# A change to a kernel

A Trainium2 kernel in raw Bass. Each change is traced through the code before it is run; then its result is given, and at the end why.

## The inputs

From the reference program:

~~~python
kernel_name = 'mk_xattn_ffn_d1_seqx_r8_256f14'
~~~

The reference program's inputs, by name, type and shape:

~~~text
x: float32 [8, 128, 256]
ctx_2048: float32 [8, 128, 256]
mask_BxS2_bk0: bool [8, 128]
L0_ffn_wa: float32 [256, 16]
L0_ffn_rg: float32 [16, 256, 128]
L0_ffn_rgb: float32 [16, 128]
L0_ffn_rw1: float32 [16, 256, 128]
L0_ffn_rb1: float32 [16, 128]
L0_ffn_rw2: float32 [16, 128, 256]
L0_ffn_rb2: float32 [16, 256]
L0_ffn_sg: float32 [2, 256, 128]
L0_ffn_sgb: float32 [2, 128]
L0_ffn_sw1: float32 [2, 256, 128]
L0_ffn_sb1: float32 [2, 128]
L0_ffn_sw2: float32 [2, 128, 256]
L0_ffn_sb2: float32 [2, 256]
~~~

## The kernel

This version passes the check below. Parts that the changes do not touch are left out, as marked.

~~~python
from contextlib import ExitStack
import concourse.bass as bass
from concourse import mybir
P = 128
F32 = mybir.dt.float32
U8 = mybir.dt.uint8
I32 = mybir.dt.int32
U32 = mybir.dt.uint32
BF16 = mybir.dt.bfloat16
ALU = mybir.AluOpType
ACT = mybir.ActivationFunctionType
AX = mybir.AxisListType
PE = mybir.EngineType.PE
DVE = mybir.EngineType.DVE
SP = mybir.EngineType.SP
EPS = 1e-5
SHUT = 2.0 ** 100
ALL_SHUT = -2.0 ** 96
def xattn_moe(nc, x, ctx_mem, mask, wa, rg, rgb, rw1, rb1, rw2, rb2, sg, sgb, sw1, sb1, sw2, sb2, out):
    T, S, D = x.shape
    E, _, F = rg.shape
    SH = sg.shape[0]
    EA = E + SH
    K = 2
    KC = D // P
    HALF = T * P // 2
    N = T * P
    TOKEN, FIRST, ROW = D, D + 1, D + 16
    GU = 2 * KC * F
    WIDTH = GU + 2 + D
    assert S == P and F == P and D == 2 * P and SH == 2 and E == 16 and T == 8
    XT = K * T - 1
    NT = E + XT
    LAST_LAG = 2
    WEIGHT_RING = 3
    OUT_RING = 8
    WEIGHTED = 2
    SLOT_RING = E
    NOWHERE = 2 * K * N
    GROUPS = ((0, 1), (1, 2), (2, 4), (4, 6), (6, 8))
    FIRST_TOGETHER = ((0, 2), (2, 5), (5, 8))
    SECOND_TOGETHER = ((0, 1), (1, 2), (2, 4), (4, 6), (6, 8))
    MARKS = N // P - 1
    HN_BANK, RANK_BANK = 4, 5
    LOGIT = 2 * P
    TURNED_PAIR_BANK = (6, 7, 0, 1)
    SHARED = ((0, 0), (1, 0), (0, 1), (1, 1))
    GATE_BANK = (6, 2, 0, 6)
    UP_BANK = (7, 3, 1, 7)
    SLOT_BANK = (4, 5)
    R_GATE_BANK = (2, 0)
    R_UP_BANK = (3, 1)
    R_DOWN_BANK = (6, 7)
    MEAN_BANK, BIAS_BANK = 5, 6
    DOWN_BANK = (4, 2, 3, 0)
    COMBINE_BANK = (5, 1)
    stack = ExitStack()
    with stack:
        def sb(name, shape, dt=F32):
            return stack.enter_context(nc.sbuf_tensor(name, shape, dt))
        def sem(name):
            return stack.enter_context(nc.semaphore(name))
        bank = [stack.enter_context(nc.psum_tensor(f"bank{i}", [P, 512], F32)) for i in range(8)]
        ident = sb("ident", [P, P])
        power = sb("power", [P, T])
        ones_row = sb("ones_row", [1, P], BF16)
        zeros = sb("zeros", [P, P])
        before = sb("before", [P, P], BF16)
        ones = sb("ones", [P, P], BF16)
        ones_f = sb("ones_f", [P, P])
        expert_no = sb("expert_no", [P, K, E])
        base_f = sb("base_f", [1, T + 1, E])
        base_row = sb("base_row", [1, T + 1, E], BF16)
        mark = sb("mark", [P, E, MARKS])
        base_of = sb("base_of", [P, E])
        extra_no = sb("extra_no", [P, XT, E])
# ... lines 77 to 82 left out
        shut_row = sb("shut_row", [1, T, P + 1], BF16)
        wa_sb = sb("wa_sb", [P, KC, E])
        wa_c = sb("wa_c", [P, KC, E])
        bias_rows = sb("bias_rows", [2 * EA, F])
        bias_t = sb("bias_t", [P, 2 * EA])
        b2_rows = sb("b2_rows", [EA, D])
        stats = sb("stats", [P, T, 6])
        mean_var = sb("mean_var", [P, T, 2])
        var_eps = sb("var_eps", [P, T])
        scale1 = sb("scale1", [P, T])
        top = sb("top", [P, 2])
        prob_inv = sb("prob_inv", [P, T])
        xc = sb("xc", [P, T, D])
# ... lines 96 to 100 left out
        acc = sb("acc", [P, T, D])
# ... lines 102 to 119 left out
        sigmoid = sb("sigmoid", [P, K, T])
        gate_sum = sb("gate_sum", [P, T])
        gate_inv = sb("gate_inv", [P, T])
        share = sb("share", [P, K, T])
        part = sb("part", [P, K, T, E])
        combine = sb("combine", [P, T, EA])
        combine_t = sb("combine_t", [EA, N])
        share_diag = sb("share_diag", [P, WEIGHTED, K, P])
        ends = sb("ends", [P, E])
        passed_mark = sb("passed_mark", [P, E, MARKS])
        extras = sb("extras", [P, E])
        extras_end = sb("extras_end", [P, E])
        extras_start = sb("extras_start", [P, E])
        to_start = sb("to_start", [P, E])
# ... lines 134 to 163 left out
        picked = slots_flat[:, 0:K * T * D].rearrange("p (t k d) -> p t k d", t=T, k=K)
        slots_dram = nc.dram_tensor("slots_dram", [E * N, ROW], F32).ap()
        results_dram = nc.dram_tensor("results_dram", [K * N, D], F32).ap()
# ... lines 167 to 179 left out
        combine_ones_made = sem("combine_ones_made")
# ... lines 181 to 184 left out
        small_in = sem("small_in")
# ... lines 186 to 231 left out
        hn_added = sem("hn_added")
# ... lines 233 to 235 left out
        best_scaled_made = sem("best_scaled_made")
        gate_exp = sem("gate_exp")
        gate_step = sem("gate_step")
        diag_made = sem("diag_made")
        weighted_made = sem("weighted_made")
        combine_made = sem("combine_made")
        combine_turned = sem("combine_turned")
        combine_copied = sem("combine_copied")
        gate_made = sem("gate_made")
        up_made = sem("up_made")
        gelu_made = sem("gelu_made")
        y_made = sem("y_made")
        shared_made = sem("shared_made")
        down_added = sem("down_added")
        slots_read = [sem(f"slots_read{c}") for c in range(SLOT_RING)]
        slots_turned = sem("slots_turned")
        slots_copied = sem("slots_copied")
# ... lines 253 to 263 left out
        second_scaled = sem("second_scaled")
        first_added = sem("first_added")
        second_added = sem("second_added")
        block = stack.enter_context(nc.Block())
        def loaded(engine, values, most):
            _, regs = nc.values_load_multi_w_load_instructions(
                values, engines=(engine,), min_val=0, max_val=most,
                skip_runtime_bounds_check_because="made on the chip as a minimum, or within the rows of its expert")
            return regs
        def weights_of(c):
            return weights[:, c, :] if c < E else w_now[:, (c - E) % WEIGHT_RING, :]
        def group_of(t):
            return [a <= t < b for a, b in GROUPS].index(True)
        def read_back(engine, t):
            engine.dma_start(picked[:, t, :, :],
                             results_dram[K * t * P:K * (t + 1) * P, :].rearrange("(p k) d -> p k d", k=K)
                             ).then_inc(picked_in[t], 16)
        @block.sync
        def _(sp):
            def load_x(g):
                a, b = GROUPS[g]
                sp.dma_start(xs[:, a:b, :], x[a:b].rearrange("t p d -> p t d")).then_inc(x_in[g], 16)
# ... lines 286 to 301 left out
            for j in range(SH):
                sp.dma_start(wg[:, j, :, :], sg[j].rearrange("(c p) f -> p c f", p=P)).then_inc(w_in[j], 16)
                sp.dma_start(wu[:, j, :, :], sw1[j].rearrange("(c p) f -> p c f", p=P)).then_inc(w_in[j], 16)
                sp.dma_start(wd[:, j, :], sw2[j]).then_inc(w_in[j], 16)
            def load_pair(i):
                e = 2 * i
                for c in range(KC):
                    for half, src in enumerate((rg, rw1)):
                        o = (half * KC + c) * F
                        sp.dma_start(weights[:, e:e + 2, o:o + F],
                                     src[e:e + 2, c * P:(c + 1) * P, :].rearrange("e p f -> p e f")
                                     ).then_inc(routed_in[i], 16)
                sp.dma_start(weights[:, e:e + 2, GU + 2:WIDTH],
                             rw2[e:e + 2].rearrange("e f d -> f e d")).then_inc(routed_in[i], 16)
            load_pair(0)
            load_pair(1)
            sp.dma_start(b2_rows[0:E, :], rb2).then_inc(small_in, 16)
            sp.dma_start(b2_rows[E:EA, :], sb2).then_inc(small_in, 16)
            load_pair(2)
            load_pair(3)
            def read_first(a, b):
                for c in range(a, b):
                    sp.dma_start(slots_in[:, c, :], slots_dram[c * N:c * N + P, :]).then_inc(slots_read[c], 16)
            for t in range(T):
                sp.wait_ge(slots_sent[t], 16 * K)
            read_first(0, 6)
            load_pair(4)
            read_first(6, 10)
            load_pair(5)
            read_first(10, E)
            load_pair(6)
            load_pair(7)
            sp.wait_ge(extras_made, 2)
            first_row = loaded(SP, extra_row[0:1, :], (E - 1) * N + N - P)
            for j in range(XT):
                sp.wait_ge(r_out_sent[j % OUT_RING], 16 * (j // OUT_RING + 1))
                sp.dma_start(slots_in[:, j, :], slots_dram[bass.ds(first_row[j], P), :]).then_inc(slots_read[j], 16)
            for j in range(OUT_RING):
                sp.wait_ge(r_out_sent[j], 16 * len(range(j, NT, OUT_RING)))
            for t in range(0, T, 2):
                read_back(sp, t)
            for t in range(T):
                if t < T - WEIGHTED:
                    sp.wait_ge(second_added, t + 1)
                else:
                    sp.wait_ge(down_added, t + 1)
                sp.dma_start(out[t:t + 1].rearrange("t p d -> p t d"), acc[:, t:t + 1, :]).then_inc(out_done, 16)
            sp.wait_ge(out_done, 16 * T)
        @block.gpsimd
        def _(pool):
            pool.memset(ident[:, :], 0.0).then_inc(ident_made, 1)
            pool.memset(ones_row[:, :], 1.0).then_inc(ones_row_made, 1)
            pool.wait_ge(ident_made, 1)
# ... lines 355 to 362 left out
            pool.iota(base_f[:, :, :], pattern=[[0, T + 1], [N, E]], base=0, channel_multiplier=0,
                      allow_small_or_imprecise_dtypes=True).then_inc(base_f_made, 1)
            pool.memset(ones[:, :], 1.0).then_inc(ones_made, 1)
            pool.memset(ones_f[:, :], 1.0).then_inc(ones_f_made, 1)
# ... lines 367 to 371 left out
            pool.iota(expert_no[:, :, :], pattern=[[0, K], [1, E]], base=0, channel_multiplier=0,
                      allow_small_or_imprecise_dtypes=True).then_inc(expert_no_made, 1)
            def first_deviations(g):
                a, b = FIRST_TOGETHER[g]
                pool.wait_ge(aggr_made, b)
                pool.tensor_scalar(var_eps[:, a:b], mean_var[:, a:b, 1], EPS, float(D), ALU.add,
                                   ALU.mult).then_inc(var_eps_made, 1)
                pool.wait_ge(var_eps_made, g + 1)
                pool.tensor_tensor(scale1[:, a:b], var_eps[:, a:b], power[:, a:b], ALU.pow).then_inc(scale1_made, 1)
            def second_deviations(g):
                a, b = SECOND_TOGETHER[g]
                pool.wait_ge(aggr2_made, b)
                pool.tensor_scalar(var_eps2[:, a:b], mean_var2[:, a:b, 1], EPS, None, ALU.add).then_inc(var_eps2_made, 1)
                pool.wait_ge(var_eps2_made, g + 1)
                pool.tensor_tensor(rstd2[:, a:b], var_eps2[:, a:b], power[:, a:b], ALU.pow).then_inc(rstd2_made, 1)
            def send_row(t, k):
                if k == 0:
                    pool.wait_ge(slot_made, t + 1)
                    pool.wait_ge(hn_made, t + 1)
                pool.indirect_dma_start(
                    out=slots_dram[:, :], out_offset=bass.IndirectOffsetOnAxis(ap=slot[:, t, k:k + 1], axis=0),
                    in_=rows[:, t, :], in_offset=None).then_inc(slots_sent[t], 16)
            def send_rows(t):
                for k in range(K):
                    send_row(t, k)
# ... lines 397 to 408 left out
            pool.iota(extra_end[:, :], pattern=[[P, XT]], base=2 * P, channel_multiplier=0,
                      allow_small_or_imprecise_dtypes=True).then_inc(tables_made, 1)
            pool.iota(row_no[:, :], pattern=[[0, 1]], base=0, channel_multiplier=1,
                      allow_small_or_imprecise_dtypes=True).then_inc(tables_made, 1)
            pool.memset(combine[:, :, E:EA], 1.0).then_inc(combine_ones_made, 1)
            second_deviations(0)
            second_deviations(1)
# ... lines 416 to 430 left out
            def send_results(c):
                pool.wait_ge(r_out_copied, c + 1)
                pool.wait_ge(dest_made, c + 1)
                pool.indirect_dma_start(
                    out=results_dram[:, :], out_offset=bass.IndirectOffsetOnAxis(ap=dest[:, c:c + 1], axis=0),
                    in_=r_out[:, c % OUT_RING, :], in_offset=None, bounds_check=K * N - 1, oob_is_err=False
                ).then_inc(r_out_sent[c % OUT_RING], 16)
            for c in range(NT):
                send_results(c)
        @block.tensor
        def _(pe):
            def turn_inputs(t):
                a, _ = GROUPS[group_of(t)]
                if t == a:
# ... lines 445 to 451 left out
                for c in range(KC):
                    mm = pe.transpose(bank[t % 4][:, c * P:(c + 1) * P], xc[:, t, c * P:(c + 1) * P], ident[:, :])
                mm.then_inc(xm_turned, 1)
            def score(t):
                pe.wait_ge(xm_copied, t + 1)
                for c in range(KC):
                    pe.matmul(bank[t % 4][:, 0:P], xm_t[:, t % 4, c, :], xm_t[:, t % 4, KC + c, :],
                              start=(c == 0), stop=False, skip_group_check=True)
                pe.matmul(bank[t % 4][:, 0:P + 1], ones_row[:, :], shut_row[:, t, :],
                          start=False, stop=True, skip_group_check=True).then_inc(scores_made, 1)
            def turn_probs(t):
                pe.wait_ge(probs_made, t + 1)
                pe.transpose(bank[t % 4][:, 2 * P:3 * P], probs[:, t % 4, 0:P], ident[:, :]).then_inc(probs_turned, 1)
            def read_out(t):
                pe.wait_ge(probs_copied, t + 1)
                pe.matmul(bank[t % 4][:, 0:D], probs_t[:, t % 4, :], mem[:, t, :],
                          start=True, stop=True).then_inc(read_made, 1)
            def turn_h(t):
                pe.wait_ge(h_made, t + 1)
                if t:
                    pe.wait_ge(best_no_made, t)
                for c in range(KC):
                    mm = pe.transpose(bank[HN_BANK][:, c * P:(c + 1) * P], acc[:, t, c * P:(c + 1) * P], ident[:, :])
                mm.then_inc(h_turned, 1)
            def wa_means():
                pe.wait_ge(wa_in, 16)
                pe.wait_ge(ones_f_made, 1)
                for c in range(KC):
                    mm = pe.matmul(bank[MEAN_BANK][:, 0:E], ones_f[:, :], wa_sb[:, c, :],
                                   start=(c == 0), stop=(c == KC - 1))
                mm.then_inc(wa_mean_made, 1)
            def turn_biases():
                pe.wait_ge(bias_in, 64)
                pe.transpose(bank[BIAS_BANK][:, 0:2 * EA], bias_rows[:, :],
                             ident[0:2 * EA, 0:2 * EA]).then_inc(bias_turned, 1)
            def logits(t):
                pe.wait_ge(h_copied, t + 1)
                for c in range(KC):
                    mm = pe.matmul(bank[HN_BANK][:, LOGIT:LOGIT + E], h_t[:, t % 2, c, :], wa_c[:, c, :],
                                   start=(c == 0), stop=(c == KC - 1))
                mm.then_inc(logits_made, 1)
            def turn_hn(i):
                pe.wait_ge(hn_made, 2 * i + 2)
                if i >= 2:
                    pe.wait_ge(h_made, i + 3)
                for s in range(2):
                    for c in range(KC):
                        mm = pe.transpose(bank[TURNED_PAIR_BANK[i]][:, c * D + s * P:c * D + (s + 1) * P],
                                          rows[:, 2 * i + s, c * P:(c + 1) * P], ident[:, :])
                mm.then_inc(hn_turned, 1)
            def bases():
                pe.wait_ge(base_row_made, 1)
                pe.matmul(bank[RANK_BANK][:, 0:(T + 1) * E], ones_row[:, :],
                          base_row[:, :, :].rearrange("p t e -> p (t e)"), start=True, stop=False,
                          skip_group_check=True)
            def count(t):
                pe.wait_ge(slot_part_made, t + 1)
                return pe.matmul(bank[RANK_BANK][:, (t + 1) * E:(T + 1) * E], ones[:, :],
                                 either[:, t:t + 1, :].broadcast_to([P, T - t, E]),
                                 start=False, stop=True, skip_group_check=True)
            def ranks(t):
                if t:
                    count(t - 1)
                pe.wait_ge(either_made, t + 1)
                pe.matmul(bank[RANK_BANK][:, t * E:(t + 1) * E], before[:, :], either[:, t, :],
                          start=False, stop=True, skip_group_check=True).then_inc(ranks_made, 1)
            def shared_gate(i, c):
                e, h = SHARED[i]
                if c == 0:
                    pe.wait_ge(hn_copied, 2 * h + 2)
                    pe.wait_ge(w_in[e], 48)
                mm = pe.matmul(bank[GATE_BANK[i]][:, :], wg[:, e, c, :], hn_t[:, c, h * HALF:(h + 1) * HALF],
                               start=(c == 0), stop=(c == KC - 1))
                if c == KC - 1:
                    mm.then_inc(gate_made, 1)
            def shared_up(i, c):
                e, h = SHARED[i]
                mm = pe.matmul(bank[UP_BANK[i]][:, :], wu[:, e, c, :], hn_t[:, c, h * HALF:(h + 1) * HALF],
                               start=(c == 0), stop=(c == KC - 1))
                if c == KC - 1:
                    mm.then_inc(up_made, 1)
            def stay_warm(products):
                for i in range(products):
                    pe.matmul(bank[7][:, 0:P], zeros[:, :], zeros[:, :], start=True, stop=True)
# ... lines 536 to 632 left out
            def turn_slots(c):
                pe.wait_ge(slots_read[c % SLOT_RING], 16 * (c // SLOT_RING + 1))
                if c == 0:
                    pe.wait_ge(best_no_made, T)
                elif c == 1:
                    pe.wait_ge(ends_copied, 1)
                else:
                    pe.wait_ge(slots_copied, c - 1)
                for k in range(KC):
                    mm = pe.transpose(bank[SLOT_BANK[c % 2]][:, k * P:(k + 1) * P],
                                      slots_in[:, c % SLOT_RING, k * P:(k + 1) * P], ident[:, :])
                mm.then_inc(slots_turned, 1)
            def routed_gate(c):
                pe.wait_ge(slots_copied, c + 1)
                if c < E:
                    if c % 2 == 0:
                        pe.wait_ge(routed_in[c // 2], 80)
                else:
                    pe.wait_ge(w_now_made, c - E + 1)
                if c < 2:
                    pe.wait_ge(gelu_made, c + 2)
                else:
                    pe.wait_ge(r_gelu_made, c - 1)
                for k in range(KC):
                    mm = pe.matmul(bank[R_GATE_BANK[c % 2]][:, 0:P], weights_of(c)[:, k * F:(k + 1) * F],
                                   slots_t[:, c % 2, k, :], start=(k == 0), stop=(k == KC - 1))
                mm.then_inc(r_gate_made, 1)
            def routed_up(c):
                if c < 2:
                    pe.wait_ge(y_made, c + 2)
                else:
                    pe.wait_ge(r_yt_made, c - 1)
                for k in range(KC):
                    mm = pe.matmul(bank[R_UP_BANK[c % 2]][:, 0:P], weights_of(c)[:, (KC + k) * F:(KC + k + 1) * F],
                                   slots_t[:, c % 2, k, :], start=(k == 0), stop=(k == KC - 1))
                mm.then_inc(r_up_made, 1)
            def routed_down(c):
                pe.wait_ge(r_yt_made, c + 1)
                if c < 2:
                    pe.wait_ge(y_made, 4)
                else:
                    pe.wait_ge(r_out_copied, c - 1)
                pe.matmul(bank[R_DOWN_BANK[c % 2]][:, 0:D], r_yt[:, c % 2, :], weights_of(c)[:, GU + 2:WIDTH],
                          start=True, stop=True).then_inc(r_down_made, 1)
            for s in range(NT + LAST_LAG):
                if s < NT:
                    turn_slots(s)
                if 1 <= s < NT + 1:
                    routed_gate(s - 1)
                    routed_up(s - 1)
                if s >= LAST_LAG:
                    routed_down(s - LAST_LAG)
            def down_place(t):
                return bank[DOWN_BANK[t // 2]][:, (t % 2) * D:(t % 2 + 1) * D]
            def shared_down(t):
                for e in range(SH):
                    pe.matmul(down_place(t), y_t[:, e, t * P:(t + 1) * P], wd[:, e, :],
                              start=(e == 0 and t % 2 == 0), stop=False, skip_group_check=True)
            def shared_bias(t):
                mm = pe.matmul(down_place(t), combine_t[:, t * P:(t + 1) * P], b2_rows[:, :],
                               start=False, stop=True, skip_group_check=True)
                if t % 2 and t < T - WEIGHTED:
                    mm.then_inc(shared_made, 1)
            def weigh_results(t):
                pe.wait_ge(picked_in[t], 16)
                for k in range(K):
                    mm = pe.matmul(down_place(t), share_diag[:, t - (T - WEIGHTED), k, :], picked[:, t, k, :],
                                   start=False, stop=True, skip_group_check=True)
                if t % 2:
                    mm.then_inc(weighted_made, 1)
            pe.wait_ge(combine_made, 1)
            pe.wait_ge(slots_copied, NT)
            pe.wait_ge(r_yt_made, NT)
            pe.wait_ge(r_gelu_made, NT)
            for t in range(T):
                mm = pe.transpose(bank[COMBINE_BANK[t // 4]][0:EA, (t % 4) * P:(t % 4 + 1) * P], combine[:, t, :],
                                  ident[:, :])
            mm.then_inc(combine_turned, 1)
            shared_down(0)
            shared_down(1)
            pe.wait_ge(small_in, 32)
            pe.wait_ge(combine_copied, 2)
            shared_bias(0)
            shared_bias(1)
            for t in range(2, T, 2):
                shared_down(t)
                shared_down(t + 1)
                shared_bias(t)
                shared_bias(t + 1)
            pe.wait_ge(diag_made, WEIGHTED * K)
            for t in range(T - WEIGHTED, T):
                weigh_results(t)
        @block.scalar
        def _(act):
            for g, (a, b) in enumerate(GROUPS):
                act.dma_start(mem[:, a:b, :], ctx_mem[a:b].rearrange("t p d -> p t d")).then_inc(mem_in[g], 16)
            def copy_inputs(t):
                act.wait_ge(xm_turned, t + 1)
                act.copy(xm_t[:, t % 4, :, :].rearrange("p c s -> p (c s)"), bank[t % 4][:, :]).then_inc(xm_copied, 1)
            def exp_scores(t):
                act.wait_ge(max_made, t + 1)
                scale = scale1[:, t:t + 1] if t < 2 else 1.0
                act.activation(probs[:, t % 4, :], bank[t % 4][:, 0:P + 1], ACT.Exp, bias=neg_max[:, t:t + 1],
                               scale=scale, accum_out=prob_sum[:, t:t + 1]).then_inc(probs_made, 1)
            def copy_probs(t):
                act.wait_ge(probs_turned, t + 1)
                act.copy(probs_t[:, t % 4, :], bank[t % 4][:, 2 * P:3 * P]).then_inc(probs_copied, 1)
            def copy_h(t):
                act.wait_ge(h_turned, t + 1)
                act.copy(h_t[:, t % 2, :, :].rearrange("p c s -> p (c s)"),
                         bank[HN_BANK][:, 0:D]).then_inc(h_copied, 1)
            def normalise(t):
                act.wait_ge(shift2_made, [a <= t < b for a, b in SECOND_TOGETHER].index(True) + 1)
                act.activation(rows[:, t, 0:D], acc[:, t, :], ACT.Identity, bias=shift2[:, t:t + 1],
                               scale=rstd2[:, t:t + 1]).then_inc(hn_made, 1)
            def copy_biases():
                act.wait_ge(bias_turned, 1)
                act.copy(bias_t[:, :], bank[BIAS_BANK][:, 0:2 * EA]).then_inc(bias_copied, 1)
                act.copy(weights[:, :, GU:GU + 2],
                         bank[BIAS_BANK][:, 0:2 * EA].rearrange("p (h e) -> p e h", h=2)[:, 0:E, :]
                         ).then_inc(bias_copied, 1)
            def copy_hn(i):
                act.wait_ge(hn_turned, i + 1)
                act.copy(hn_t[:, :, i * D:(i + 1) * D],
                         bank[TURNED_PAIR_BANK[i]][:, :].rearrange("p (c s) -> p c s", c=KC)).then_inc(hn_copied, 1)
# ... lines 758 to 808 left out
            def copy_slots(c):
                act.wait_ge(slots_turned, c + 1)
                if c >= 2:
                    act.wait_ge(r_up_made, c - 1)
                act.copy(slots_t[:, c % 2, :, :].rearrange("p k s -> p (k s)"),
                         bank[SLOT_BANK[c % 2]][:, 0:D]).then_inc(slots_copied, 1)
            def routed_gelu(c):
                act.wait_ge(r_gate_made, c + 1)
                if c >= 2:
                    act.wait_ge(r_yt_made, c - 1)
                if c >= E:
                    act.wait_ge(w_now_made, c - E + 1)
                act.activation(r_gated[:, c % 2, :], bank[R_GATE_BANK[c % 2]][:, 0:P], ACT.Gelu,
                               bias=weights_of(c)[:, GU:GU + 1]).then_inc(r_gelu_made, 1)
            def copy_out(c):
                act.wait_ge(r_down_made, c + 1)
                if c >= OUT_RING:
                    act.wait_ge(r_out_sent[c % OUT_RING], 16 * (c // OUT_RING))
                act.copy(r_out[:, c % OUT_RING, :], bank[R_DOWN_BANK[c % 2]][:, 0:D]).then_inc(r_out_copied, 1)
            def spread_share(i):
                act.wait_ge(gate_step, 5)
                act.mul(share_diag[:, i // K, i % K, :], ident[:, :],
                        share[:, i % K, T - WEIGHTED + i // K:T - WEIGHTED + i // K + 1]).then_inc(diag_made, 1)
            for s in range(NT + LAST_LAG):
                if s < NT:
                    copy_slots(s)
                if 1 <= s < NT + 1:
                    routed_gelu(s - 1)
                if s >= LAST_LAG:
                    copy_out(s - LAST_LAG)
                if 0 <= s - 20 < WEIGHTED * K:
                    spread_share(s - 20)
            act.wait_ge(combine_turned, 1)
            for q in range(2):
                act.copy(combine_t[:, q * HALF:(q + 1) * HALF],
                         bank[COMBINE_BANK[q]][0:EA, :]).then_inc(combine_copied, 1)
            for j in range(OUT_RING):
                act.wait_ge(r_out_sent[j], 16 * len(range(j, NT, OUT_RING)))
            for t in range(0, T, 2):
                read_back(act, t + 1)
            def scale_second(t):
                act.wait_ge(picked_in[t], 16)
                act.mul(picked[:, t, 1, :], picked[:, t, 1, :], share[:, 1, t:t + 1]).then_inc(second_scaled, 1)
            for t in range(T - WEIGHTED):
                scale_second(t)
        @block.vector
        def _(dve):
            def first_moments(t):
                a, _ = GROUPS[group_of(t)]
                if t == a:
                    dve.wait_ge(x_in[group_of(t)], 16)
                dve.bn_stats(stats[:, t, :], xs[:, t, :]).then_inc(stat_made, 1)
                dve.wait_ge(stat_made, t + 1)
                dve.bn_aggr(mean_var[:, t, :], stats[:, t, :]).then_inc(aggr_made, 1)
            def center(t):
                dve.wait_ge(aggr_made, t + 1)
                if t < 2:
                    dve.tensor_scalar(xc[:, t, :], xs[:, t, :], mean_var[:, t, 0:1], None,
                                      ALU.subtract).then_inc(xc_made, 1)
                else:
                    dve.wait_ge(scale1_made, [a <= t < b for a, b in FIRST_TOGETHER].index(True) + 1)
                    dve.tensor_scalar(xc[:, t, :], xs[:, t, :], mean_var[:, t, 0:1], scale1[:, t:t + 1],
                                      ALU.subtract, ALU.mult).then_inc(xc_made, 1)
            def maximum(t):
                dve.wait_ge(scores_made, t + 1)
                if t < 2:
                    dve.tensor_reduce(top[:, t:t + 1], bank[t % 4][:, 0:P + 1], AX.X, ALU.max,
                                      negate=True).then_inc(top_made, 1)
                    dve.wait_ge(top_made, t + 1)
                    dve.wait_ge(scale1_made, 1)
                    dve.tensor_tensor(neg_max[:, t:t + 1], top[:, t:t + 1], scale1[:, t:t + 1],
                                      ALU.mult).then_inc(max_made, 1)
                else:
                    dve.tensor_reduce(neg_max[:, t:t + 1], bank[t % 4][:, 0:P + 1], AX.X, ALU.max,
                                      negate=True).then_inc(max_made, 1)
            def invert_sum(t):
                dve.wait_ge(probs_made, t + 1)
                dve.reciprocal(prob_inv[:, t:t + 1], prob_sum[:, t:t + 1]).then_inc(prob_inv_made, 1)
            def add_readout(t):
                dve.wait_ge(read_made, t + 1)
                dve.wait_ge(prob_inv_made, t + 1)
                dve.scalar_tensor_tensor(out=acc[:, t, :], in0=bank[t % 4][:, 0:D], scalar=prob_inv[:, t:t + 1],
                                         in1=xs[:, t, :], op0=ALU.mult, op1=ALU.add).then_inc(h_made, 1)
            def second_moments(t):
                dve.wait_ge(h_made, t + 1)
                dve.bn_stats(stats2[:, t, :], acc[:, t, :]).then_inc(stat2_made, 1)
                dve.wait_ge(stat2_made, t + 1)
                dve.bn_aggr(mean_var2[:, t, :], stats2[:, t, :]).then_inc(aggr2_made, 1)
            def second_shift(g):
                a, b = SECOND_TOGETHER[g]
                dve.wait_ge(aggr2_made, b)
                dve.wait_ge(rstd2_made, g + 1)
                dve.scalar_tensor_tensor(out=shift2[:, a:b], in0=mean_var2[:, a:b, 0], scalar=-1.0,
                                         in1=rstd2[:, a:b], op0=ALU.mult, op1=ALU.mult).then_inc(shift2_made, 1)
            def center_wa():
                dve.wait_ge(wa_in, 16)
                dve.wait_ge(wa_mean_made, 1)
                dve.scalar_tensor_tensor(out=wa_c[:, :, :],
                                         in0=bank[MEAN_BANK][:, 0:E].rearrange("p (o e) -> p o e", o=1)
                                         .broadcast_to([P, KC, E]), scalar=-1.0 / D, in1=wa_sb[:, :, :],
                                         op0=ALU.mult, op1=ALU.add).then_inc(wa_c_made, 1)
# ... lines 910 to 922 left out
            def place(t):
                dve.wait_ge(ranks_made, t + 1)
                dve.tensor_tensor(slot_part[:, t, :, :], chosen[:, t, :, :],
                                  bank[RANK_BANK][:, t * E:(t + 1) * E].rearrange("p (o e) -> p o e", o=1)
                                  .broadcast_to([P, K, E]), ALU.mult).then_inc(slot_part_made, 1)
                dve.wait_ge(slot_part_made, t + 1)
                with nc.allow_low_precision(reason="whole numbers below 2 ** 24"):
                    dve.tensor_reduce(slot[:, t, :], slot_part[:, t, :, :], AX.X, ALU.add).then_inc(slot_made, 1)
            dve.memset(zeros[:, :], 0.0).then_inc(zeros_made, 1)
            def shut_rows():
                dve.wait_ge(mask_in, 16)
                dve.tensor_scalar(shut_row[:, :, 0:P], mask_row[:, :].rearrange("o (t m) -> o t m", t=T), SHUT, -SHUT,
                                  ALU.mult, ALU.add).then_inc(shut_made, 1)
# ... lines 936 to 1013 left out
            def extra(ins):
                step[0] += 1
                ins.then_inc(extra_step, 1)
                return step[0]
            def over_marks(v):
                return v.rearrange("p (e o) -> p e o", o=1).broadcast_to([P, E, MARKS])
            def over_extras(v):
                return v.rearrange("p (o e) -> p o e", o=1).broadcast_to([P, XT, E])
            def over_experts(v):
                return v.rearrange("p (j o) -> p j o", o=1).broadcast_to([P, XT, E])
            def shared_product(i):
                e, h = SHARED[i]
                dve.wait_ge(up_made, i + 1)
                dve.wait_ge(gelu_made, i + 1)
                y = y_t[:, e, h * HALF:(h + 1) * HALF]
                dve.scalar_tensor_tensor(out=y, in0=bank[UP_BANK[i]][:, :], scalar=bias_t[:, EA + E + e:EA + E + e + 1], in1=y,
                                         op0=ALU.add, op1=ALU.mult).then_inc(y_made, 1)
# ... lines 1031 to 1089 left out
            def gates(s):
# ... lines 1091 to 1111 left out
                                      ALU.mult).then_inc(gate_step, 1)
                elif s == 12:
                    dve.wait_ge(gate_step, 7)
                    dve.wait_ge(combine_ones_made, 1)
                    dve.tensor_tensor(combine[:, :, 0:E], part[:, 0, :, :], part[:, 1, :, :],
                                      ALU.add).then_inc(combine_made, 1)
            def multiply(c):
                dve.wait_ge(r_up_made, c + 1)
                dve.wait_ge(r_gelu_made, c + 1)
                if c >= 2:
                    dve.wait_ge(r_down_made, c - 1)
                dve.scalar_tensor_tensor(out=r_yt[:, c % 2, :], in0=bank[R_UP_BANK[c % 2]][:, 0:P],
                                         scalar=weights_of(c)[:, GU + 1:GU + 2], in1=r_gated[:, c % 2, :],
                                         op0=ALU.add, op1=ALU.mult).then_inc(r_yt_made, 1)
            def copy_weights(j):
                if j == 0:
                    for i in range(E // 2):
                        dve.wait_ge(routed_in[i], 80)
                if j >= WEIGHT_RING:
                    dve.wait_ge(r_down_made, E + j - WEIGHT_RING + 1)
                dve.tensor_copy(w_now[:, j % WEIGHT_RING, :],
                                weights[:, bass.ds(expert[j], 1), :].rearrange("p o m -> p (o m)")
                                ).then_inc(w_now_made, 1)
            def find_dest(c):
# ... lines 1136 to 1141 left out
                else:
# ... lines 1143 to 1147 left out
                    dve.tensor_tensor(dest[:, c:c + 1], dest_raw[:, j:j + 1], shut_dest[:, j:j + 1],
                                      ALU.max).then_inc(dest_made, 1)
            def add_hn(t):
                dve.wait_ge(hn_made, t + 1)
                dve.wait_ge(h_turned, t + 1)
                dve.tensor_tensor(acc[:, t, :], acc[:, t, :], rows[:, t, 0:D], ALU.add).then_inc(hn_added, 1)
            for c in range(NT):
                find_dest(c)
# ... lines 1156 to 1159 left out
                    gates(c)
                if c == 12:
                    dve.wait_ge(extras_made, 2)
                    expert = loaded(DVE, extra_expert[0:1, :], E - 1)
                if 0 <= c + 2 - E < XT:
                    copy_weights(c + 2 - E)
                if 8 <= c < 16:
                    add_hn(c - 8)
            def add_shared(t):
                if t < T - WEIGHTED:
                    dve.wait_ge(shared_made, t // 2 + 1)
                else:
                    dve.wait_ge(weighted_made, (t - (T - WEIGHTED)) // 2 + 1)
                dve.wait_ge(hn_added, t + 1)
                dve.tensor_tensor(acc[:, t, :], bank[DOWN_BANK[t // 2]][:, (t % 2) * D:(t % 2 + 1) * D], acc[:, t, :],
                                  ALU.add).then_inc(down_added, 1)
            def add_picked(t):
                dve.wait_ge(picked_in[t], 16)
                dve.wait_ge(down_added, t + 1)
                dve.scalar_tensor_tensor(out=acc[:, t, :], in0=picked[:, t, 0, :], scalar=share[:, 0, t:t + 1],
                                         in1=acc[:, t, :], op0=ALU.mult, op1=ALU.add).then_inc(first_added, 1)
                dve.wait_ge(first_added, t + 1)
                dve.wait_ge(second_scaled, t + 1)
                dve.tensor_tensor(acc[:, t, :], acc[:, t, :], picked[:, t, 1, :], ALU.add).then_inc(second_added, 1)
            for t in range(4):
                add_shared(t)
            add_picked(0)
            add_picked(1)
            add_shared(4)
            add_shared(5)
            for t in range(2, T - WEIGHTED):
                add_picked(t)
            for t in range(T - WEIGHTED, T):
                add_shared(t)
_INS = ["x", "ctx_2048", "mask_BxS2_bk0", "L0_ffn_wa", "L0_ffn_rg", "L0_ffn_rgb", "L0_ffn_rw1", "L0_ffn_rb1",
        "L0_ffn_rw2", "L0_ffn_rb2", "L0_ffn_sg", "L0_ffn_sgb", "L0_ffn_sw1", "L0_ffn_sb1", "L0_ffn_sw2",
        "L0_ffn_sb2"]
_OUTS = [((8, 128, 256), "float32")]
def kernel(**inputs):
    import numpy as _np
# ... lines 1200 to 1204 left out
    for name in _INS:
        a = _np.ascontiguousarray(inputs[name])
        arrays[f"in_{name}_dram"] = a
        args.append(nc.dram_tensor(f"in_{name}_dram", a.shape, _mybir.dt.from_np(a.dtype), kind="ExternalInput").ap())
    for i, (shape, dtype) in enumerate(_OUTS):
        dt = _mybir.dt.from_np(_np.dtype(dtype))
        args.append(nc.dram_tensor(f"out_{i}_dram", shape, dt, kind="ExternalOutput").ap())
# ... lines 1212 to 1216 left out
~~~

## The check

Each version is built for the chip and then run in the instruction-level simulator with its race detector on. The run must end, and the outputs must be finite and agree with the reference within bounds. A version can fail by a data race, a semaphore race, a deadlock, NaN or inf, wrong values, a read of memory that it has not written, or a refusal by the build. The simulator fills memory that was never written with NaN and refuses most reads of bytes that still belong to an earlier tile. The race detector takes semaphore waits and drains, with what follows from them, as order. Queue order serves between TensorE's matmuls and transposes, except in the row-tile case below; on another engine it does not order a compute instruction's write after an earlier compute instruction's read, whatever the distance. It also counts as data races, when nothing orders them, two engines on one PSUM bank and 32-partition quadrant, reads included; two matmuls from different row tiles of one tiling mode into one bank and quadrant; and two Pool instructions in which different Q7 cores both read or both write the same 16 partitions, the cores being counted from each operand's start partition. A wait on an engine's compute instruction covers its earlier compute instructions. Most reads of SBUF or PSUM bytes last written under another tensor's name are refused, padding included.

## Change 1, to the kernel above

~~~diff
--- before.py
+++ after.py
@@ -34,7 +34,13 @@
     LAST_LAG = 2
     WEIGHT_RING = 3
     OUT_RING = 8
-    WEIGHTED = 2
+    WEIGHTED = (2, 3, 4, 7)
+    ADDED = (0, 1, 5, 6)
+    SUMMED = (0, 1, 5, 6, 2, 3, 4, 7)
+    FINISHED = (0, 1, 5, 2, 3, 4, 6, 7)
+    PIECES = 3
+    FIRST_BLOCKS = 4
+    BLOCKS = (FIRST_BLOCKS, PIECES * PIECES - FIRST_BLOCKS)
     SLOT_RING = E
     NOWHERE = 2 * K * N
     GROUPS = ((0, 1), (1, 2), (2, 4), (4, 6), (6, 8))
@@ -67,6 +73,7 @@
         zeros = sb("zeros", [P, P])
         before = sb("before", [P, P], BF16)
         ones = sb("ones", [P, P], BF16)
+        ident_b = sb("ident_b", [P, P], BF16)
         ones_f = sb("ones_f", [P, P])
         expert_no = sb("expert_no", [P, K, E])
         base_f = sb("base_f", [1, T + 1, E])
@@ -86,6 +93,9 @@
         bias_rows = sb("bias_rows", [2 * EA, F])
         bias_t = sb("bias_t", [P, 2 * EA])
         b2_rows = sb("b2_rows", [EA, D])
+        b2_rest = sb("b2_rest", [EA, PIECES - 1, D])
+        b2_pieces = sb("b2_pieces", [EA, PIECES, D], BF16)
+        b2_blocks = sb("b2_blocks", [BLOCKS[1] * EA, 2, D], BF16)
         stats = sb("stats", [P, T, 6])
         mean_var = sb("mean_var", [P, T, 2])
         var_eps = sb("var_eps", [P, T])
@@ -123,8 +133,10 @@
         share = sb("share", [P, K, T])
         part = sb("part", [P, K, T, E])
         combine = sb("combine", [P, T, EA])
-        combine_t = sb("combine_t", [EA, N])
-        share_diag = sb("share_diag", [P, WEIGHTED, K, P])
+        combine_rest = sb("combine_rest", [P, PIECES - 1, T, EA])
+        combine_pieces = sb("combine_pieces", [P, T, PIECES * PIECES, EA], BF16)
+        combine_t = sb("combine_t", [BLOCKS[1] * EA, 2, T, P], BF16)
+        share_diag = sb("share_diag", [P, len(WEIGHTED), K, P])
         ends = sb("ends", [P, E])
         passed_mark = sb("passed_mark", [P, E, MARKS])
         extras = sb("extras", [P, E])
@@ -239,6 +251,10 @@
         diag_made = sem("diag_made")
         weighted_made = sem("weighted_made")
         combine_made = sem("combine_made")
+        combine_piece_made = sem("combine_piece_made")
+        ident_b_made = sem("ident_b_made")
+        b2_piece_made = sem("b2_piece_made")
+        b2_blocks_in = sem("b2_blocks_in")
         combine_turned = sem("combine_turned")
         combine_copied = sem("combine_copied")
         gate_made = sem("gate_made")
@@ -331,6 +347,11 @@
             read_first(10, E)
             load_pair(6)
             load_pair(7)
+            sp.wait_ge(b2_piece_made, 2 * PIECES - 1)
+            for m in range(PIECES * PIECES):
+                half, o = m // FIRST_BLOCKS > 0, m if m < FIRST_BLOCKS else m - FIRST_BLOCKS
+                sp.dma_start(b2_blocks[o * EA:(o + 1) * EA, int(half), :],
+                             b2_pieces[:, m % PIECES, :]).then_inc(b2_blocks_in, 16)
             sp.wait_ge(extras_made, 2)
             first_row = loaded(SP, extra_row[0:1, :], (E - 1) * N + N - P)
             for j in range(XT):
@@ -340,11 +361,11 @@
                 sp.wait_ge(r_out_sent[j], 16 * len(range(j, NT, OUT_RING)))
             for t in range(0, T, 2):
                 read_back(sp, t)
-            for t in range(T):
-                if t < T - WEIGHTED:
-                    sp.wait_ge(second_added, t + 1)
+            for t in FINISHED:
+                if t in ADDED:
+                    sp.wait_ge(second_added, ADDED.index(t) + 1)
                 else:
-                    sp.wait_ge(down_added, t + 1)
+                    sp.wait_ge(down_added, SUMMED.index(t) + 1)
                 sp.dma_start(out[t:t + 1].rearrange("t p d -> p t d"), acc[:, t:t + 1, :]).then_inc(out_done, 16)
             sp.wait_ge(out_done, 16 * T)
         @block.gpsimd
@@ -435,6 +456,17 @@
                     out=results_dram[:, :], out_offset=bass.IndirectOffsetOnAxis(ap=dest[:, c:c + 1], axis=0),
                     in_=r_out[:, c % OUT_RING, :], in_offset=None, bounds_check=K * N - 1, oob_is_err=False
                 ).then_inc(r_out_sent[c % OUT_RING], 16)
+            pool.tensor_copy(ident_b[:, :], ident[:, :]).then_inc(ident_b_made, 1)
+            pool.wait_ge(small_in, 32)
+            pool.tensor_copy(b2_pieces[:, 0, :], b2_rows[:, :]).then_inc(b2_piece_made, 1)
+            pool.wait_ge(b2_piece_made, 1)
+            pool.tensor_tensor(b2_rest[:, 0, :], b2_rows[:, :], b2_pieces[:, 0, :], ALU.subtract).then_inc(b2_piece_made, 1)
+            pool.wait_ge(b2_piece_made, 2)
+            pool.tensor_copy(b2_pieces[:, 1, :], b2_rest[:, 0, :]).then_inc(b2_piece_made, 1)
+            pool.wait_ge(b2_piece_made, 3)
+            pool.tensor_tensor(b2_rest[:, 1, :], b2_rest[:, 0, :], b2_pieces[:, 1, :], ALU.subtract).then_inc(b2_piece_made, 1)
+            pool.wait_ge(b2_piece_made, 4)
+            pool.tensor_copy(b2_pieces[:, 2, :], b2_rest[:, 1, :]).then_inc(b2_piece_made, 1)
             for c in range(NT):
                 send_results(c)
         @block.tensor
@@ -674,12 +706,26 @@
                     pe.wait_ge(r_out_copied, c - 1)
                 pe.matmul(bank[R_DOWN_BANK[c % 2]][:, 0:D], r_yt[:, c % 2, :], weights_of(c)[:, GU + 2:WIDTH],
                           start=True, stop=True).then_inc(r_down_made, 1)
+            def turn_combine(q):
+                for t in range(q * T // 2, (q + 1) * T // 2):
+                    for half, o in enumerate((0, FIRST_BLOCKS)):
+                        rows_of = BLOCKS[half] * EA
+                        at = half * HALF + t % (T // 2) * P
+                        mm = pe.transpose(bank[COMBINE_BANK[q]][:, :].bitcast(BF16)[0:rows_of, at:at + P],
+                                          combine_pieces[:, t, o:o + BLOCKS[half], :].rearrange("p m e -> p (m e)"),
+                                          ident_b[:, :])
+                mm.then_inc(combine_turned, 1)
             for s in range(NT + LAST_LAG):
                 if s < NT:
                     turn_slots(s)
                 if 1 <= s < NT + 1:
                     routed_gate(s - 1)
                     routed_up(s - 1)
+                if s == NT + 1:
+                    pe.wait_ge(combine_piece_made, 2 * PIECES - 1)
+                    pe.wait_ge(ident_b_made, 1)
+                    pe.wait_ge(slots_copied, NT - 1)
+                    turn_combine(0)
                 if s >= LAST_LAG:
                     routed_down(s - LAST_LAG)
             def down_place(t):
@@ -689,38 +735,30 @@
                     pe.matmul(down_place(t), y_t[:, e, t * P:(t + 1) * P], wd[:, e, :],
                               start=(e == 0 and t % 2 == 0), stop=False, skip_group_check=True)
             def shared_bias(t):
-                mm = pe.matmul(down_place(t), combine_t[:, t * P:(t + 1) * P], b2_rows[:, :],
-                               start=False, stop=True, skip_group_check=True)
-                if t % 2 and t < T - WEIGHTED:
+                for half in range(2):
+                    mm = pe.matmul(down_place(t), combine_t[0:BLOCKS[half] * EA, half, t, :],
+                                   b2_blocks[0:BLOCKS[half] * EA, half, :], start=False, stop=True, skip_group_check=True)
+                if t in ADDED:
                     mm.then_inc(shared_made, 1)
             def weigh_results(t):
                 pe.wait_ge(picked_in[t], 16)
                 for k in range(K):
-                    mm = pe.matmul(down_place(t), share_diag[:, t - (T - WEIGHTED), k, :], picked[:, t, k, :],
+                    mm = pe.matmul(down_place(t), share_diag[:, WEIGHTED.index(t), k, :], picked[:, t, k, :],
                                    start=False, stop=True, skip_group_check=True)
-                if t % 2:
-                    mm.then_inc(weighted_made, 1)
-            pe.wait_ge(combine_made, 1)
+                mm.then_inc(weighted_made, 1)
             pe.wait_ge(slots_copied, NT)
             pe.wait_ge(r_yt_made, NT)
             pe.wait_ge(r_gelu_made, NT)
-            for t in range(T):
-                mm = pe.transpose(bank[COMBINE_BANK[t // 4]][0:EA, (t % 4) * P:(t % 4 + 1) * P], combine[:, t, :],
-                                  ident[:, :])
-            mm.then_inc(combine_turned, 1)
-            shared_down(0)
-            shared_down(1)
-            pe.wait_ge(small_in, 32)
-            pe.wait_ge(combine_copied, 2)
-            shared_bias(0)
-            shared_bias(1)
-            for t in range(2, T, 2):
-                shared_down(t)
-                shared_down(t + 1)
-                shared_bias(t)
-                shared_bias(t + 1)
-            pe.wait_ge(diag_made, WEIGHTED * K)
-            for t in range(T - WEIGHTED, T):
+            turn_combine(1)
+            for h in range(2):
+                for t in range(h * T // 2, (h + 1) * T // 2):
+                    shared_down(t)
+                pe.wait_ge(b2_blocks_in, 16 * PIECES * PIECES)
+                pe.wait_ge(combine_copied, 2 * h + 2)
+                for t in range(h * T // 2, (h + 1) * T // 2):
+                    shared_bias(t)
+            pe.wait_ge(diag_made, len(WEIGHTED) * K)
+            for t in WEIGHTED:
                 weigh_results(t)
         @block.scalar
         def _(act):
@@ -828,7 +866,7 @@
             def spread_share(i):
                 act.wait_ge(gate_step, 5)
                 act.mul(share_diag[:, i // K, i % K, :], ident[:, :],
-                        share[:, i % K, T - WEIGHTED + i // K:T - WEIGHTED + i // K + 1]).then_inc(diag_made, 1)
+                        share[:, i % K, WEIGHTED[i // K]:WEIGHTED[i // K] + 1]).then_inc(diag_made, 1)
             for s in range(NT + LAST_LAG):
                 if s < NT:
                     copy_slots(s)
@@ -836,12 +874,14 @@
                     routed_gelu(s - 1)
                 if s >= LAST_LAG:
                     copy_out(s - LAST_LAG)
-                if 0 <= s - 20 < WEIGHTED * K:
+                if 0 <= s - 20 < len(WEIGHTED) * K:
                     spread_share(s - 20)
-            act.wait_ge(combine_turned, 1)
             for q in range(2):
-                act.copy(combine_t[:, q * HALF:(q + 1) * HALF],
-                         bank[COMBINE_BANK[q]][0:EA, :]).then_inc(combine_copied, 1)
+                act.wait_ge(combine_turned, q + 1)
+                for half, blocks in enumerate(BLOCKS):
+                    act.copy(combine_t[0:blocks * EA, half, q * T // 2:(q + 1) * T // 2, :].rearrange("r t s -> r (t s)"),
+                             bank[COMBINE_BANK[q]][:, :].bitcast(BF16)[0:blocks * EA, half * HALF:(half + 1) * HALF]
+                             ).then_inc(combine_copied, 1)
             for j in range(OUT_RING):
                 act.wait_ge(r_out_sent[j], 16 * len(range(j, NT, OUT_RING)))
             for t in range(0, T, 2):
@@ -849,7 +889,7 @@
             def scale_second(t):
                 act.wait_ge(picked_in[t], 16)
                 act.mul(picked[:, t, 1, :], picked[:, t, 1, :], share[:, 1, t:t + 1]).then_inc(second_scaled, 1)
-            for t in range(T - WEIGHTED):
+            for t in ADDED:
                 scale_second(t)
         @block.vector
         def _(dve):
@@ -1115,6 +1155,19 @@
                     dve.wait_ge(combine_ones_made, 1)
                     dve.tensor_tensor(combine[:, :, 0:E], part[:, 0, :, :], part[:, 1, :, :],
                                       ALU.add).then_inc(combine_made, 1)
+            def split_combine(i):
+                left = combine[:, :, :] if i == 0 else combine_rest[:, i - 1, :, :]
+                dve.wait_ge(combine_made, 1)
+                dve.wait_ge(combine_ones_made, 1)
+                if i:
+                    dve.wait_ge(combine_piece_made, 2 * i)
+                dve.tensor_copy(combine_pieces[:, :, PIECES * i:PIECES * (i + 1), :],
+                                left.rearrange("p t (o e) -> p t o e", o=1).broadcast_to([P, T, PIECES, EA])
+                                ).then_inc(combine_piece_made, 1)
+                if i < PIECES - 1:
+                    dve.wait_ge(combine_piece_made, 2 * i + 1)
+                    dve.tensor_tensor(combine_rest[:, i, :, :], left, combine_pieces[:, :, PIECES * i, :],
+                                      ALU.subtract).then_inc(combine_piece_made, 1)
             def multiply(c):
                 dve.wait_ge(r_up_made, c + 1)
                 dve.wait_ge(r_gelu_made, c + 1)
@@ -1163,34 +1216,38 @@
                     expert = loaded(DVE, extra_expert[0:1, :], E - 1)
                 if 0 <= c + 2 - E < XT:
                     copy_weights(c + 2 - E)
-                if 8 <= c < 16:
-                    add_hn(c - 8)
+                if 12 <= c < 12 + PIECES:
+                    split_combine(c - 12)
             def add_shared(t):
-                if t < T - WEIGHTED:
-                    dve.wait_ge(shared_made, t // 2 + 1)
+                if t in ADDED:
+                    dve.wait_ge(shared_made, ADDED.index(t) + 1)
                 else:
-                    dve.wait_ge(weighted_made, (t - (T - WEIGHTED)) // 2 + 1)
+                    dve.wait_ge(weighted_made, WEIGHTED.index(t) + 1)
                 dve.wait_ge(hn_added, t + 1)
                 dve.tensor_tensor(acc[:, t, :], bank[DOWN_BANK[t // 2]][:, (t % 2) * D:(t % 2 + 1) * D], acc[:, t, :],
                                   ALU.add).then_inc(down_added, 1)
             def add_picked(t):
                 dve.wait_ge(picked_in[t], 16)
-                dve.wait_ge(down_added, t + 1)
+                dve.wait_ge(down_added, SUMMED.index(t) + 1)
                 dve.scalar_tensor_tensor(out=acc[:, t, :], in0=picked[:, t, 0, :], scalar=share[:, 0, t:t + 1],
                                          in1=acc[:, t, :], op0=ALU.mult, op1=ALU.add).then_inc(first_added, 1)
-                dve.wait_ge(first_added, t + 1)
-                dve.wait_ge(second_scaled, t + 1)
+                dve.wait_ge(first_added, ADDED.index(t) + 1)
+                dve.wait_ge(second_scaled, ADDED.index(t) + 1)
                 dve.tensor_tensor(acc[:, t, :], acc[:, t, :], picked[:, t, 1, :], ALU.add).then_inc(second_added, 1)
-            for t in range(4):
-                add_shared(t)
+            for t in range(T):
+                add_hn(t)
+            add_shared(0)
+            add_shared(1)
             add_picked(0)
             add_picked(1)
+            add_shared(5)
+            add_shared(6)
+            add_picked(5)
+            add_shared(2)
+            add_shared(3)
             add_shared(4)
-            add_shared(5)
-            for t in range(2, T - WEIGHTED):
-                add_picked(t)
-            for t in range(T - WEIGHTED, T):
-                add_shared(t)
+            add_picked(6)
+            add_shared(7)
 _INS = ["x", "ctx_2048", "mask_BxS2_bk0", "L0_ffn_wa", "L0_ffn_rg", "L0_ffn_rgb", "L0_ffn_rw1", "L0_ffn_rb1",
         "L0_ffn_rw2", "L0_ffn_rb2", "L0_ffn_sg", "L0_ffn_sgb", "L0_ffn_sw1", "L0_ffn_sb1", "L0_ffn_sw2",
         "L0_ffn_sb2"]
~~~

### Trace

**Step 1. The hunks, in order.**
- Constants: `WEIGHTED = (2, 3, 4, 7)`, `ADDED = (0, 1, 5, 6)`, `SUMMED`, `FINISHED`, `PIECES = 3`, `BLOCKS = (4, 5)`.
- Buffers: `ident_b`, `b2_rest`, `b2_pieces`, `b2_blocks`, `combine_rest`, `combine_pieces` are new. `combine_t` becomes BF16 `[90, 2, 8, 128]`, and `share_diag` grows to 4 entries.
- Semaphores: `combine_piece_made`, `ident_b_made`, `b2_piece_made`, `b2_blocks_in`.
- SP: nine SBUF-to-SBUF DMAs into `b2_blocks`, and output in `FINISHED` order.
- Pool: `ident_b` and the split of `b2_rows` in three.
- PE: `turn_combine(q)` into banks 5 and 1, `shared_bias` as two BF16 matmuls, new increments of `shared_made` and `weighted_made`, a new order of the tail.
- ACT: `spread_share` to 8 trips, copies of `combine_t` in halves, `scale_second` over `ADDED`.
- DVE: `split_combine`, `add_hn` after the loop, a new order of `add_shared` and `add_picked`.

**Step 2. Pool and SP split of b2.** Pool waits `small_in` 32, met by the two loads of `b2_rows`. Its increments of `b2_piece_made` run 1 (piece 0), 2 (rest 0), 3 (piece 1), 4 (rest 1), 5 (piece 2), each read behind a wait for its producer. SP waits for 2 * 3 - 1 = 5. For m = 0, 3, 4, 8 the destination is (half 0, rows 0..17), (0, 54..71), (1, 0..17), (1, 72..89), from pieces 0, 0, 1, 2. Half 0 is filled to 72 rows and half 1 to 90, which is exactly what the matmuls read. PE waits `b2_blocks_in` 144, the full sum of nine. For `ident_b`, Pool reads `ident` after its own wait on `var_eps_made` in the deviations, which covers the earlier Pool writes. Part of `ident`'s making is left out, but it lies before that wait.

**Step 3. Could SP's new wait deadlock?** SP has already issued every `load_pair` and `read_first` when it waits for 5. Pool reaches its split with `send_rows` behind it and ahead of `send_results`. The only SP work held back is the extra reads, which themselves need results sent. Lines of Pool just before are left out; the printed ones show no cycle.

**Step 4. split_combine.** At c = 12 `gates(c)` precedes it in the loop body and `gates(12)` increments `combine_made`; the condition on the call is left out. Counts: i = 0 gives 1 and 2, i = 1 waits 2 and gives 3 and 4, i = 2 waits 4 and gives 5. PE waits 5. Shapes are `[P, 8, 3, 18]` on both sides. Block m holds piece m // 3 of `combine` and meets piece m % 3 of b2, so all nine products are summed.

**Step 5. turn_combine.** A BF16 view of a bank has 1024 columns. Last offset: 512 + 3 * 128 + 128 = 1024, inside the bank. The output is BF16, as the input is, with unit step and an even run that starts on a 4-byte boundary (`at` is a multiple of 128), so each pair is an aligned word as the Trainium skill's PSUM page asks of a 2-byte transpose. Bank 5 was last used by slot c = 29. `slots_copied` ≥ 30 covers that copy, and c = 30 goes to bank 4. For q = 1, bank 1 was last read by `multiply(29)`, and `r_yt_made` ≥ 31 covers it. ACT waits `combine_turned` q + 1, and PE waits `combine_copied` 2 and then 4, one count per copy, so both halves of each q are in.

**Step 6. Overwriting the down banks.** `DOWN_BANK` is (4, 2, 3, 0). Bank 4 is freed by `slots_copied` 31, banks 2 and 0 by `r_gelu_made` 31, bank 3 by `r_yt_made` 31. In each bank the even t starts with `start=True`, and the odd t finds its bits clear, overwrites, then adds. Those sums hold.

**Step 7. Who shares a bank with whom when DVE reads?** `down_place(t)` is `bank[DOWN_BANK[t // 2]]` at columns `(t % 2) * D`. So t = 0 and t = 1 share bank 4, all 128 partitions. The old lines were `if t % 2 and t < T - WEIGHTED: mm.then_inc(shared_made, 1)` with a wait for `t // 2 + 1`, so DVE was released only when both halves of the bank were finished. Now `if t in ADDED: mm.then_inc(shared_made, 1)` fires after t = 0 alone.

PE by hand for h = 0: `shared_down(0..3)`, then `shared_bias(0)` with two matmuls into bank 4 columns 0..255, the second making `shared_made` 1. Then `shared_bias(1)` issues two matmuls into bank 4 columns 256..511 with no wait in between. DVE: `add_shared(0)` waits `shared_made` ≥ `ADDED.index(0) + 1` = 1 and `hn_added` ≥ 1, then reads bank 4 columns 0..255.

Does anything order that read against `shared_bias(1)`? `hn_added` comes from DVE itself. PE's next waits are `b2_blocks_in`, `combine_copied` 4 and `diag_made`, none from this read, and all after `shared_bias(1)`. So a TensorE write and a VectorE read of bank 4 in all four quadrants are unordered. The Trainium skill's page on PSUM says disjoint columns of one bank and quadrant still collide, and that guarding must be by bank and quadrant.

**Step 8. The other pairs.** t = 5 is in bank 3 with t = 4. `add_shared(5)` waits `shared_made` 3, while `weigh_results(4)` later writes bank 3 after only `picked_in[4]` and `diag_made`. t = 6 is in bank 0 with t = 7, whose `shared_bias(7)` follows the increment directly. `add_shared(2)` waits `weighted_made` 1, while `weigh_results(3)` writes bank 2. The same fault stands in each of these pairs.

**Step 9. The rest of the DVE and ACT tail.** `down_added` follows 0, 1, 5, 6, 2, 3, 4, 7, which is `SUMMED`. `first_added`, `second_scaled` and `second_added` follow `ADDED`. `FINISHED` waits for those counts. `spread_share` runs at s = 20..27, inside 33 trips. `add_hn` after the loop still waits `hn_made` and `h_turned`, so its writes to `acc` follow the ACT and PE reads. These close.

**Step 10. Weighing.** The arithmetic, counts and new operands trace through. What remains is that `shared_made` and `weighted_made` now release DVE on a bank to which PE still has writes queued. The lack of order exists on every schedule, first at `add_shared(0)` against `shared_bias(1)` in bank 4. The forecast is a reported PSUM bank conflict.

Verdict before the run: it fails with a data race (chance of passing: 4 in 100).

### Result

The version failed with a data race.

~~~text
PsumBankConflict: PSUM bank conflict (core 0): DVE READ(bank4) and the earlier PE WRITE(bank4) both use PSUM bank 4, partitions 0-31, and nothing orders them: the earlier instruction is PE instruction #426 and engine DVE is only synchronized with PE instructions through #424.
Prior Instruction I-1377 :  PE Matmult out=[dt.float32@bank4_set+256:[[512, 128], [1, 256]]] in=[dt.bfloat16@b2_blocks_set+256:[[512, 90], [1, 256]], dt.bfloat16@combine_t_set+1152:[[2048, 90], [1, 128]]] start_tensor_calc=False stop_tensor_calc=True tile_size=(128, 128) tile_position=(0, 0)  update:S[shared_made]++1
Current Instruction I-2592 : DVE TensorTensor wait:S[hn_added]>=1 out=[dt.float32@acc_set:[[2048, 128], [1, 256]]] in=[dt.float32@bank4_set:[[512, 128], [1, 256]], dt.float32@acc_set:[[2048, 128], [1, 256]]] op=AluOpType.add  update:S[down_added]++1
~~~

## Trying a fix

Step 7 found this fault: PE #426, second matmul of `shared_bias(1)`, writes bank 4 while `add_shared(0)` is ordered only through #424. A repair releases DVE per finished bank; for step 8's mixed pairs, `weigh_results` must also wait for the DVE read of the bank's other half.

~~~diff
--- before.py
+++ after.py
@@ -739,8 +739,10 @@
                     mm = pe.matmul(down_place(t), combine_t[0:BLOCKS[half] * EA, half, t, :],
                                    b2_blocks[0:BLOCKS[half] * EA, half, :], start=False, stop=True, skip_group_check=True)
-                if t in ADDED:
+                if t % 2:
                     mm.then_inc(shared_made, 1)
             def weigh_results(t):
                 pe.wait_ge(picked_in[t], 16)
+                if t ^ 1 in ADDED:
+                    pe.wait_ge(down_added, SUMMED.index(t ^ 1) + 1)
                 for k in range(K):
                     mm = pe.matmul(down_place(t), share_diag[:, WEIGHTED.index(t), k, :], picked[:, t, k, :],
@@ -1221,7 +1223,7 @@
             def add_shared(t):
                 if t in ADDED:
-                    dve.wait_ge(shared_made, ADDED.index(t) + 1)
+                    dve.wait_ge(shared_made, t // 2 + 1)
                 else:
-                    dve.wait_ge(weighted_made, WEIGHTED.index(t) + 1)
+                    dve.wait_ge(weighted_made, max(WEIGHTED.index(u) for u in WEIGHTED if u // 2 == t // 2) + 1)
                 dve.wait_ge(hn_added, t + 1)
                 dve.tensor_tensor(acc[:, t, :], bank[DOWN_BANK[t // 2]][:, (t % 2) * D:(t % 2 + 1) * D], acc[:, t, :],
~~~

`shared_made` counts four finished banks: t = 0 and 1 wait for 1, t = 5 for 3, t = 6 for 4. t = 2 and 3 wait for `weighted_made` 2. `weigh_results(4)` and `(7)` wait for `down_added` 3 and 4. Those reads come before DVE waits for tiles 2 and 3, which PE weighs first, so no cycle appears. A fault hidden later in the tail is the main remaining risk. Chance of passing: 88 in 100.

The patched version passed the check.

The run confirms the new order in the simulator; the patched version was not run on a chip. The try says too much in "counts four finished banks": a count of `shared_made` ends the shared and bias parts of a bank, while `weigh_results` still writes banks 2, 3 and 0; for banks 3 and 0 the new PE waits order those writes after the reads of t = 5 and t = 6. The patch cures the fault in all four banks and keeps the change's order of tiles. It gives up early reads of t = 0, 2 and 6 and makes PE wait for DVE before `weigh_results(4)` and `weigh_results(7)`. With `ADDED` made of whole bank pairs, those PE waits would be needless; no hunk ran alone.

## Why change 1 failed

The trn2 PSUM rule decides: no two engines may use one bank and 32-partition quadrant unordered, even at disjoint columns. The Trainium skill's PSUM page states it.

Before the change, `shared_made` at odd t and DVE's wait for `t // 2 + 1` protected the reads of t = 0 to 5, and `weighted_made`, raised only at t = 7, those of t = 6 and 7.

Results on a chip could be wrong: by that page, an overlap raises `PSUM_COLLISION` and the reader mostly gets wrong data. Whether these two overlap in time there was not run.

The trace in hindsight. The forecast was right, and step 7 decided it: its pair is the one in the message.

Step 8 errs in "after only `picked_in[4]` and `diag_made`": `weigh_results(2)` and `weigh_results(3)` come first, so PE also waits `picked_in[2]` and `picked_in[3]`. None of these follows the DVE read, so its finding stands. The further pairs in banks 3, 0 and 2 were not reported by the failing run, which names the pair in bank 4; the patched version orders them too.

Step 3 is too narrow in "The only SP work held back is the extra reads": the `b2_blocks` DMAs, `read_back` and the stores of `out` also lie behind that wait. They need the pieces or the sent results in any case, so its finding of no cycle stands.

Steps 2, 3 and 4 leaned partly on left-out lines: the making of `ident`, Pool's order, and the condition on `gates(c)`. The patch leaves these parts alone, so its pass settles those doubts for the simulator.

To carry over. When a semaphore increment moves from the last matmul into a PSUM bank to an earlier one, list every later matmul into that same bank and 32-partition quadrant, other columns included, and check that each is ordered against the reading engine: before the read by the reader's wait, or after it by a wait of the TensorE's own.
